# A change to a kernel

A Trainium2 kernel in Tile for eight cores. Each change is traced through the code before it is run; then its result is given, and at the end why.

## The inputs

From the reference program:

~~~python
kernel_name = 'mk_xattn_ffn_d1_seqx_r8_f7040b'
~~~

The reference program's inputs, by name, type and shape, before any split over the cores:

~~~text
x: bfloat16 [16, 128, 256]
ctx_2048: bfloat16 [16, 128, 256]
L0_xattn_Wq: bfloat16 [512, 256]
L0_xattn_Wk: bfloat16 [256, 64]
L0_xattn_Wv: bfloat16 [256, 64]
L0_xattn_Wsk: bfloat16 [256, 64]
L0_xattn_Wsv: bfloat16 [256, 64]
L0_xattn_Wo: bfloat16 [256, 256]
L0_ffn_w1: bfloat16 [1024, 256]
L0_ffn_w2: bfloat16 [256, 1024]
~~~

## The kernel

This version passes the check below.

~~~python
import ml_dtypes
import numpy as np
import concourse.bass as bass
import concourse.tile as tile
from concourse import mybir
ACT = mybir.ActivationFunctionType
ALU = mybir.AluOpType
ENG = mybir.EngineType
BF = mybir.dt.bfloat16
F16 = mybir.dt.float16
F32 = mybir.dt.float32
AX = mybir.AxisListType
EPS = 1e-5
MAGIC = 1536.0
NEG = -1.0e30
ALL = [list(range(8))]
def input_shard_spec():
    eight = ("core_a", "core_b", "hbm")
    return {
        "x": (eight, None, None),
        "ctx_2048": (eight, None, None),
        "L0_ffn_w1": (eight, None),
        "L0_ffn_w2": (None, eight),
    }
def _bias_table():
    kk = np.arange(32)[:, None]
    qq = np.arange(32)[None, :]
    def lane(delta, window):
        ok = (delta >= 0) & (delta < window)
        return delta, ok
    main = [lane(32 + qq - kk, 64), lane(32 + qq - kk, 32), lane(qq - kk, 64), lane(qq - kk, 32)]
    extra = [lane(qq - kk, 64), lane(qq - kk, 32), lane(64 + qq - kk, 64), lane(64 + qq - kk, 64)]
    out = np.zeros((128, 8, 3, 4, 32), np.float32)
    for h in range(32):
        slope = 2.0 ** (-8.0 * h / 32)
        for t, lanes in enumerate((main, main, extra)):
            for l, (delta, ok) in enumerate(lanes):
                r = 32 * ((l + (h // 4) % 2) % 4)
                out[r : r + 32, h // 4, t, h % 4] = np.where(ok, -slope * delta, NEG)
    return out.reshape(128, 3072).astype(ml_dtypes.bfloat16)
def kernel(tc, ins, outs):
    nc = tc.nc
    out = outs[0]
    x, ctxt = ins["x"], ins["ctx_2048"]
    bias_d = nc.inline_tensor(_bias_table(), name="bias_tab")
    ident_d = nc.inline_tensor(np.eye(128, dtype=np.float32).astype(ml_dtypes.bfloat16), name="ident_tab")
    gm = np.zeros((128, 4), np.float32)
    for p in range(128):
        gm[p, (p % 32) // 8] = 1.0 / np.sqrt(8.0)
    gmask_d = nc.inline_tensor(gm, name="gmask_tab")
    with (
        tc.sbuf_pool(name="const", bufs=1) as cp,
        tc.sbuf_pool(name="work", bufs=2) as wp,
        tc.sbuf_pool(name="pexp", bufs=4) as pp,
        tc.psum_pool(name="psum", bufs=1) as ps_pool,
    ):
        def bank(shape, dtype, name, b):
            return ps_pool.tile(shape, dtype, name=name, offset=2048 * b)
        xs = cp.tile([128, 2, 256], BF, name="xs")
        cs = cp.tile([128, 2, 256], BF, name="cs")
        wq = cp.tile([128, 4, 256], BF, name="wq")
        wk = cp.tile([128, 2, 2, 64], BF, name="wk")
        wv = cp.tile([128, 2, 2, 64], BF, name="wv")
        wo = cp.tile([128, 2, 256], BF, name="wo")
        woc = cp.tile([128, 2, 257], BF, name="woc")
        ws = cp.tile([128, 2, 256], BF, name="ws")
        bt = cp.tile([128, 8, 3, 128], BF, name="bt")
        idb = cp.tile([128, 128], BF, name="idb")
        idh = cp.tile([128, 128], F16, name="idh")
        gmask = cp.tile([128, 4], F32, name="gmask")
        mhalf = cp.tile([128, 4], F32, name="mhalf")
        ones = cp.tile([128, 128], F32, name="ones")
        warm = cp.tile([128, 512], BF, name="warm")
        dummy = cp.tile([128, 1], F32, name="dummy")
        wkx = cp.tile([128, 2, 2, 8, 4, 8], BF, name="wkx")
        vt = [cp.tile([128, 6, 8, 9], BF, name=f"vt{b}") for b in range(2)]
        atc = cp.tile([128, 2, 2, 128], BF, name="atc")
        atx = [cp.tile([128, 2, 128], BF, name=f"atx{b}") for b in range(2)]
        kt = [cp.tile([128, 2, 4, 2, 32], BF, name=f"kt{b}") for b in range(2)]
        kx = [cp.tile([128, 2, 3, 128], BF, name=f"kx{b}") for b in range(2)]
        qb = [cp.tile([128, 2, 4, 128], BF, name=f"qb{b}") for b in range(2)]
        pv = [bank([128, 4, 128], F32, f"pv{i}", 6 + i) for i in range(2)]
        ss = cp.tile([128, 2], F32, name="ss")
        rs = cp.tile([128, 8, 2], F32, name="rs")
        wt_mine = cp.tile([128, 4, 128], BF, name="wt_mine")
        wt = cp.tile([128, 8, 4, 128], BF, name="wt")
        mine = [cp.tile([128, 256], BF, name=f"mine{b}") for b in range(2)]
        ev = [cp.tile([128, 8, 256], BF, name=f"ev{b}") for b in range(2)]
        irms = cp.tile([128, 2], F32, name="irms")
        rms = cp.tile([128, 2], F32, name="rms")
        V, S, G, T = nc.vector, nc.scalar, nc.gpsimd, nc.tensor
        with (
            tc.manual_schedule(engines={ENG.PE, ENG.Activation, ENG.DVE, ENG.Pool, ENG.SP}),
            tc.collective(
                replica_groups=ALL, shared_outs=[rs[:], wt[:], ev[0][:], ev[1][:]], sems=4
            ) as cc,
        ):
            sem_ss, sem_wt, sem_0, sem_1 = cc.sems
            btv = bias_d[:, :].rearrange("p (h t c) -> p h t c", h=8, t=3)
            nc.sync.dma_start(out=xs[:], in_=x.rearrange("b t d -> t b d"))
            S.dma_start(out=cs[:], in_=ctxt.rearrange("b t d -> t b d"))
            nc.sync.dma_start(out=idb[:], in_=ident_d[:, :])
            S.dma_start(out=wk[:, 0], in_=ins["L0_xattn_Wsk"].rearrange("(k p) c -> p k c", p=128))
            nc.sync.dma_start(out=wk[:, 1], in_=ins["L0_xattn_Wk"].rearrange("(k p) c -> p k c", p=128))
            nc.sync.dma_start(out=wq[:], in_=ins["L0_xattn_Wq"].rearrange("(k p) c -> p k c", p=128))
            nc.sync.dma_start(out=gmask[:], in_=gmask_d[:, :])
            nc.sync.dma_start(out=bt[:, 0:2], in_=btv[:, 0:2])
            nc.sync.dma_start(out=ws[:, 0], in_=ins["L0_ffn_w1"][:, :])
            nc.sync.dma_start(
                out=ws[:, 1].rearrange("p (k f) -> p k f", k=2),
                in_=ins["L0_ffn_w2"].rearrange("(k p) f -> p k f", p=128),
            )
            nc.sync.dma_start(out=wv[:, 0], in_=ins["L0_xattn_Wsv"].rearrange("(k p) c -> p k c", p=128))
            nc.sync.dma_start(out=wv[:, 1], in_=ins["L0_xattn_Wv"].rearrange("(k p) c -> p k c", p=128))
            nc.sync.dma_start(out=bt[:, 2:8], in_=btv[:, 2:8])
            nc.sync.dma_start(out=wo[:], in_=ins["L0_xattn_Wo"].rearrange("(k p) c -> p k c", p=128))
            V.memset(warm[:].bitcast(F32), 0.0)
            V.memset(dummy[:], 0.0)
            for b in range(2):
                V.memset(pv[b][:], 0.0)
            S.activation(out=dummy[:], in_=dummy[:], func=ACT.Exp)
            G.memset(mhalf[:, 0:2], -0.5)
            G.memset(mhalf[:, 2:4], 0.5)
            G.memset(ones[:], 1.0)
            def init_v(b):
                G.memset(vt[b][:], 0.0)
                G.memset(vt[b][:, 0:3, :, 8:9], 1.0)
                for ty, lanes in ((3, (0, 1)), (4, (3,)), (5, (2,))):
                    for l in lanes:
                        G.memset(vt[b][32 * l : 32 * l + 32, ty, :, 8:9], 1.0)
            G.memset(kx[0][:], 0.0)
            init_v(0)
            def expand_k(s, eng):
                eng(
                    out=wkx[:, s].rearrange("p k h g d -> p (k h) g d"),
                    in_=wk[:, s].rearrange("p k (h d) -> p (k h) d", d=8).unsqueeze(2).broadcast_to([128, 16, 4, 8]),
                )
            expand_k(0, S.copy)
            def wake(n, bk):
                t = bank([128, 512], F32, f"wake{wake.n}", bk)
                wake.n += 1
                for _ in range(n):
                    T.matmul(t[:], warm[:, 0:128], warm[:], start=True, stop=True, skip_group_check=True)
            wake.n = 0
            wake(6, 2)
            mvs, ves, rstd, xn, xc = [], [], [], [], []
            for b in range(2):
                st = wp.tile([128, V.BN_STATS_DIM], F32, name=f"st{b}")
                mv = cp.tile([128, 3], F32, name=f"mv{b}")
                V.bn_stats(out=st[:], in_=xs[:, b])
                V.bn_aggr(out=mv[:, 0:2], in_=st[:])
                V.tensor_scalar(out=mv[:, 2:3], in0=mv[:, 1:2], scalar1=EPS, scalar2=None, op0=ALU.add)
                r = cp.tile([128, 1], F32, name=f"rstd{b}")
                G.tensor_tensor(out=r[:], in0=mv[:, 2:3], in1=mhalf[:, 0:1], op=ALU.pow)
                mvs.append(mv)
                rstd.append(r)
                xn.append(cp.tile([128, 256], BF, name=f"xn{b}"))
                xc.append(cp.tile([128, 256], F32, name=f"xc{b}"))
                if b == 0:
                    expand_k(1, G.tensor_copy)
            G.memset(kx[1][:], 0.0)
            init_v(1)
            tpc = bank([128, 4, 128], BF, "tpc", 4)
            for b in range(2):
                for c in range(2):
                    T.transpose(tpc[:, 2 * b + c], cs[:, b, c * 128 : c * 128 + 128], idb[:])
            S.copy(out=atc[:].rearrange("p b k t -> p (b k) t"), in_=tpc[:])
            wake(1, 2)
            def norm(b):
                V.tensor_scalar(
                    out=xn[b][:], in0=xs[:, b], scalar1=mvs[b][:, 0:1], scalar2=rstd[b][:, 0:1], op0=ALU.subtract, op1=ALU.mult
                )
                tp = bank([128, 2, 128], BF, f"tpx{b}", (5, 3)[b])
                for c in range(2):
                    T.transpose(tp[:, c], xn[b][:, c * 128 : c * 128 + 128], idb[:])
                V.tensor_copy(out=atx[b][:], in_=tp[:])
            def act(b, s, kc):
                return atc[:, b, kc] if s == 0 else atx[b][:, kc]
            kps, qps = {}, {}
            def proj_kq(b, ch):
                if b == 0 or ch == 0:
                    nch = 1 if b == 0 else 2
                    kt_ = bank([128, nch, 2, 128], F32, f"kp{b}{ch}", ((0, 4)[ch], 4)[b])
                    qt_ = bank([128, nch, 128], F32, f"qp{b}{ch}", ((1, 5)[ch], 5)[b])
                    for k in range(nch):
                        kps[b, ch + k] = kt_[:, k]
                        qps[b, ch + k] = qt_[:, k : k + 1]
                kp, qp = kps[b, ch], qps[b, ch]
                for s in range(2):
                    for kc in range(2):
                        T.matmul(
                            kp[:, s],
                            wkx[:, s, kc, 4 * ch : 4 * ch + 4].rearrange("p h g d -> p (h g d)"),
                            act(b, s, kc),
                            start=(kc == 0),
                            stop=(kc == 1),
                        )
                for kc in range(4):
                    T.matmul(
                        qp[:, 0], wq[:, kc, ch * 128 : ch * 128 + 128], act(b, kc // 2, kc % 2), start=(kc == 0), stop=(kc == 3)
                    )
            def evac_k(b, ch):
                S.copy(
                    out=kt[b][:, ch].rearrange("p c s k -> p s c k"),
                    in_=kps[b, ch].rearrange("p s (c k) -> p s c k", k=32),
                )
            def extra_k(b, chs):
                G.tensor_copy(out=kx[b][:, chs, 0, 0:64], in_=kt[b][:, chs, 0].rearrange("p h s k -> p h (s k)"))
                G.tensor_copy(out=kx[b][:, chs, 1, 96:128], in_=kt[b][:, chs, 0, 0])
                G.tensor_copy(out=kx[b][:, chs, 2, 64:96], in_=kt[b][:, chs, 1, 0])
            def evac_q(b, ch):
                V.tensor_tensor(
                    out=qb[b][:, ch],
                    in0=qps[b, ch].broadcast_to([128, 4, 128]),
                    in1=gmask[:].unsqueeze(2).broadcast_to([128, 4, 128]),
                    op=ALU.mult,
                )
            vps = {}
            def proj_v(b):
                vps[b] = vp = bank([128, 4, 64], F32, f"vp{b}", 5 - b)
                for i in range(4):
                    lanes = ((0, i), (1, i), (0, i + 1), (1, i + 1)) if i < 3 else ((0, 0), (1, 0), (0, 1), (0, 0))
                    for kc in range(2):
                        for l, (s, c) in enumerate(lanes):
                            T.matmul(
                                vp[32 * l : 32 * l + 32, i],
                                act(b, s, kc)[:, 32 * c : 32 * c + 32],
                                wv[:, s, kc],
                                start=(kc == 0),
                                stop=(kc == 1),
                                tile_position=(0, 32 * l),
                                skip_group_check=True,
                            )
            def evac_v(b):
                vp = vps[b]
                V.tensor_copy(out=vt[b][:, 0:3, :, 0:8], in_=vp[:, 0:3].rearrange("p i (h d) -> p i h d", d=8))
                for ty, l, n in ((3, 0, 2), (4, 3, 1), (5, 2, 1)):
                    r = slice(32 * l, 32 * l + 32 * n)
                    V.tensor_copy(out=vt[b][r, ty, :, 0:8], in_=vp[r, 3].rearrange("p (h d) -> p h d", d=8))
            pes = {}
            def scores(u):
                b, ch, jp = u // 4, (u // 2) % 2, u % 2
                ps = bank([128, 2, 512], F32, f"sc{u}", (2, 0)[u % 2])
                for jj in range(2):
                    hk = ch * 4 + jp * 2 + jj
                    for l in range(4):
                        k = 32 * ((l + jj) % 4)
                        src = bt[k : k + 32, hk]
                        T.matmul(
                            ps[32 * l : 32 * l + 32, jj],
                            idb[k : k + 32, k : k + 32],
                            bass.AP(src.tensor, src.offset, [src.ap[0], [128, 2], [128, 2], [1, 128]]),
                            start=True, stop=False, skip_group_check=True, tile_position=(k, 32 * l),
                        )
                for t in range(3):
                    for jj in range(2):
                        j = jp * 2 + jj
                        r = slice(32 * j, 32 * j + 32)
                        i = t + 1
                        T.matmul(
                            ps[:, jj, 128 * t : 128 * t + 128],
                            kt[b][r, ch, t : t + 2].rearrange("p c s k -> p (c s k)"),
                            qb[b][r, ch, :, 32 * i : 32 * i + 32],
                            start=False, stop=False, skip_group_check=True, tile_position=(32 * j, 0),
                        )
                for t, i in enumerate((0, 2, 3)):
                    for jj in range(2):
                        j = jp * 2 + jj
                        r = slice(32 * j, 32 * j + 32)
                        T.matmul(
                            ps[:, jj, 384:512],
                            kx[b][r, ch, t],
                            qb[b][r, ch, :, 32 * i : 32 * i + 32],
                            start=False, stop=(t == 2), skip_group_check=True, tile_position=(32 * j, 0),
                        )
                pe = pp.tile([128, 2, 4, 128], BF, name="pe")
                S.activation(
                    out=pe[:].rearrange("p a b c -> p (a b c)"), in_=ps[:].rearrange("p a b -> p (a b)"), func=ACT.Exp
                )
                pes[u] = pe
            def values(u0):
                b, ch = u0 // 4, (u0 // 2) % 2
                pvt = pv[ch]
                for t in range(6):
                    i = (1, 2, 3, 0, 2, 3)[t]
                    for j in range(4):
                        T.matmul(
                            pvt[32 * j : 32 * j + 9, i],
                            vt[b][:, t, ch * 4 + j],
                            pes[u0 + j // 2][:, j % 2, min(t, 3)],
                            start=(t == 0), stop=(t == 5), skip_group_check=True, tile_position=(0, 32 * j),
                        )
            ots = {}
            def finish_heads(b, ch):
                tq = wp.tile([128, 16, 32], F32, name="tq")
                V.transpose(out=tq[:].rearrange("p a b -> p (a b)"), in_=pv[ch][:].rearrange("p a b -> p (a b)"))
                rc = wp.tile([128, 16, 1], F32, name="rc")
                V.reciprocal(out=rc[:], in_=tq[:, :, 8:9])
                on = wp.tile([128, 16, 8], BF, name="on")
                V.tensor_tensor(out=on[:], in0=tq[:, :, 0:8], in1=rc[:].broadcast_to([128, 16, 8]), op=ALU.mult)
                ot = wp.tile([128, 128], BF, name=f"ot{ch}")
                V.transpose(out=ot[:], in_=on[:].rearrange("p a b -> p (a b)"))
                ots[b, ch] = ot
            def weights_sumsq():
                sq = wp.tile([128, 256], BF, name="sq")
                for w in range(2):
                    S.activation(out=sq[:], in_=ws[:, w], func=ACT.Square, accum_out=ss[:, w : w + 1])
                inc = cc.remote_dma_broadcast_einops(rs[:], ss[:], remote_sem=sem_ss, repeat="R p f -> S p R f")
                cc.wait_inc(sem_ss, inc, acquire=[rs[:]])
            ms = cp.tile([128, 2], F32, name="ms")
            def weights_scale():
                tot = wp.tile([128, 2], F32, name="tot")
                V.tensor_reduce(out=tot[:], in_=rs[:].rearrange("p r w -> p w r"), axis=AX.X, op=ALU.add)
                tp = bank([128, 2], F32, "wtot", 4)
                T.matmul(tp[:], ones[:], tot[:], start=True, stop=True)
                V.tensor_scalar(out=ms[:], in0=tp[:], scalar1=1.0 / (1024 * 256), scalar2=EPS, op0=ALU.mult, op1=ALU.max)
                G.tensor_tensor(out=rms[:], in0=ms[:], in1=mhalf[:, 0:2], op=ALU.pow)
            wf = cp.tile([128, 4, 128], F16, name="wf")
            def weights_quant():
                for w in range(2):
                    G.tensor_scalar(
                        out=wf[:, 2 * w : 2 * w + 2].rearrange("p a b -> p (a b)"), in0=ws[:, w],
                        scalar1=rms[:, w : w + 1], scalar2=MAGIC, op0=ALU.mult, op1=ALU.add,
                    )
                G.tensor_tensor(out=irms[:], in0=ms[:], in1=mhalf[:, 2:4], op=ALU.pow)
            def weights_share():
                tp = bank([128, 4, 128], F16, "wtr", 4)
                for c in range(4):
                    T.transpose(tp[:, c], wf[:, c], idh[:])
                wc = wp.tile([128, 4, 128], F16, name="wc")
                V.tensor_scalar(out=wc[:], in0=tp[:], scalar1=MAGIC + 1.0, scalar2=MAGIC - 1.0, op0=ALU.min, op1=ALU.max)
                V.tensor_scalar(out=wt_mine[:], in0=wc[:], scalar1=-MAGIC, scalar2=None, op0=ALU.add)
                inc = cc.remote_dma_broadcast_einops(
                    wt[:].rearrange("p r c f -> p r (c f)"), wt_mine[:].rearrange("p c f -> p (c f)"),
                    remote_sem=sem_wt, repeat="R p f -> S p R f",
                )
                cc.wait_inc(sem_wt, inc, acquire=[wt[:]])
            def center_wo():
                wsum = wp.tile([128, 2], F32, name="wsum")
                V.tensor_reduce(out=wsum[:], in_=wo[:], axis=AX.X, op=ALU.add)
                wneg = wp.tile([128, 2], F32, name="wneg")
                G.tensor_scalar(out=wneg[:], in0=wsum[:], scalar1=-1.0 / 256.0, scalar2=0.0, op0=ALU.mult, op1=ALU.add)
                for c in range(2):
                    G.tensor_scalar(
                        out=woc[:, c, 0:256], in0=wo[:, c], scalar1=wneg[:, c : c + 1], scalar2=1.0, op0=ALU.add, op1=ALU.mult
                    )
                    G.tensor_scalar(
                        out=woc[:, c, 256:257], in0=wneg[:, c : c + 1], scalar1=-1.0, scalar2=0.0, op0=ALU.mult, op1=ALU.add
                    )
            def center_x():
                for b in range(2):
                    nm = wp.tile([128, 1], F32, name="nm")
                    G.tensor_scalar(out=nm[:], in0=mvs[b][:, 0:1], scalar1=-1.0, scalar2=0.0, op0=ALU.mult, op1=ALU.add)
                    G.tensor_scalar(out=xc[b][:], in0=xs[:, b], scalar1=nm[:], scalar2=1.0, op0=ALU.add, op1=ALU.mult)
            st = [dict(), dict()]
            def ffn_a(b, bk):
                yp = bank([128, 257], F32, f"yp{b}", bk[0])
                for ch in range(2):
                    T.matmul(yp[:], ots[b, ch][:], woc[:, ch], start=(ch == 0), stop=(ch == 1))
                c = wp.tile([128, 256], F32, name="cx")
                sc = wp.tile([128, 4], F32, name="scal")
                V.tensor_tensor(out=c[:], in0=yp[:, 0:256], in1=xc[b][:], op=ALU.add)
                V.tensor_reduce(out=sc[:, 0:1], in_=c[:], axis=AX.X, op=ALU.max, apply_absolute_value=True)
                V.tensor_scalar(
                    out=sc[:, 1:2], in0=sc[:, 0:1], scalar1=float(EPS * np.sqrt(EPS)), scalar2=1.0 / 127.0, op0=ALU.max, op1=ALU.mult
                )
                V.reciprocal(out=sc[:, 2:3], in_=sc[:, 1:2])
                uq = wp.tile([128, 256], F16, name="uq")
                V.tensor_scalar(out=uq[:], in0=c[:], scalar1=sc[:, 2:3], scalar2=MAGIC, op0=ALU.mult, op1=ALU.add)
                tp = bank([128, 2, 128], F16, f"tpu{b}", bk[1])
                for k in range(2):
                    T.transpose(tp[:, k], uq[:, k * 128 : k * 128 + 128], idh[:])
                vs = wp.tile([128, 1], F32, name="vs")
                jk = wp.tile([128, 256], BF, name="jkv")
                S.activation(out=jk[:], in_=c[:], func=ACT.Square, accum_out=vs[:])
                m1 = wp.tile([128, 1], F32, name="m1")
                V.tensor_tensor(out=m1[:], in0=yp[:, 256:257], in1=mvs[b][:, 0:1], op=ALU.add)
                hs = wp.tile([128, 4], F32, name="hs")
                G.tensor_scalar(out=hs[:, 1:2], in0=vs[:], scalar1=1.0 / 256.0, scalar2=EPS, op0=ALU.mult, op1=ALU.add)
                G.tensor_tensor(out=hs[:, 2:3], in0=hs[:, 1:2], in1=mhalf[:, 0:1], op=ALU.pow)
                G.tensor_tensor(out=hs[:, 0:1], in0=sc[:, 1:2], in1=irms[:, 0:1], op=ALU.mult)
                G.tensor_tensor(out=hs[:, 3:4], in0=hs[:, 0:1], in1=hs[:, 2:3], op=ALU.mult)
                x1 = wp.tile([128, 256], F32, name="x1")
                G.tensor_scalar(out=x1[:], in0=c[:], scalar1=m1[:], scalar2=1.0, op0=ALU.add, op1=ALU.mult)
                st[b].update(x1=x1, hs=hs, tp=tp)
            def ffn_b(b, bk, eng):
                uqt = wp.tile([128, 2, 128], BF, name="uqt")
                if eng is V:
                    V.tensor_scalar(out=uqt[:], in0=st[b]["tp"][:], scalar1=-MAGIC, scalar2=None, op0=ALU.add)
                else:
                    S.activation(out=uqt[:], in_=st[b]["tp"][:], func=ACT.Copy, bias=-MAGIC)
                st[b]["hp"] = []
                for hf in range(2):
                    hp = bank([128, 512], F32, f"hp{b}{hf}", bk[hf])
                    for c in range(2):
                        T.matmul(hp[:], uqt[:, c], wt[:, 4 * hf : 4 * hf + 4, c], start=(c == 0), stop=(c == 1))
                    st[b]["hp"].append(hp)
            def gelu(b):
                hg = wp.tile([128, 1024], F32, name="hg")
                for hf in range(2):
                    S.activation(
                        out=hg[:, 512 * hf : 512 * hf + 512], in_=st[b]["hp"][hf][:], func=ACT.Gelu, scale=st[b]["hs"][:, 3:4]
                    )
                st[b]["hg"] = hg
            def absmax(b, fused):
                hg = st[b]["hg"]
                hm = wp.tile([128, 3], F32, name="hm")
                s2 = wp.tile([128, 3], F32, name="s2")
                if fused:
                    jk = wp.tile([128, 512], F32, name="jk")
                    V.tensor_tensor_reduce(
                        out=jk[:], in0=hg[:, 0:512], in1=hg[:, 512:1024], scale=1.0, scalar=EPS,
                        op0=ALU.abs_max, op1=ALU.max, accum_out=hm[:, 2:3],
                    )
                else:
                    for hf in range(2):
                        V.tensor_reduce(
                            out=hm[:, hf : hf + 1], in_=hg[:, 512 * hf : 512 * hf + 512], axis=AX.X, op=ALU.max,
                            apply_absolute_value=True,
                        )
                    V.tensor_scalar(out=hm[:, 2:3], in0=hm[:, 0:1], scalar1=hm[:, 1:2], scalar2=EPS, op0=ALU.max, op1=ALU.max)
                V.tensor_scalar(out=s2[:, 0:1], in0=hm[:, 2:3], scalar1=1.0 / 127.0, scalar2=None, op0=ALU.mult)
                V.reciprocal(out=s2[:, 1:2], in_=s2[:, 0:1])
                st[b]["s2"] = s2
            def requant(b, bk, parts):
                hg, s2 = st[b]["hg"], st[b]["s2"]
                hq = wp.tile([128, 1024], F16, name="hq")
                for eng, lo, hi in parts:
                    if eng is S:
                        S.activation(out=hq[:, lo:hi], in_=hg[:, lo:hi], func=ACT.Copy, scale=s2[:, 1:2], bias=MAGIC)
                    else:
                        eng.tensor_scalar(
                            out=hq[:, lo:hi], in0=hg[:, lo:hi], scalar1=s2[:, 1:2], scalar2=MAGIC, op0=ALU.mult, op1=ALU.add
                        )
                G.tensor_tensor(out=s2[:, 2:3], in0=s2[:, 0:1], in1=irms[:, 1:2], op=ALU.mult)
                tps = []
                for hf in range(2):
                    tp = bank([128, 4, 128], F16, f"tph{b}{hf}", bk[hf])
                    for f in range(4):
                        T.transpose(tp[:, f], hq[:, (4 * hf + f) * 128 : (4 * hf + f) * 128 + 128], idh[:])
                    tps.append(tp)
                st[b]["tps"] = tps
            def hq_evac(b, engs):
                st[b]["hqt"] = hqt = wp.tile([128, 8, 128], BF, name="hqt")
                for hf in range(2):
                    if engs[hf] is V:
                        V.tensor_scalar(
                            out=hqt[:, 4 * hf : 4 * hf + 4], in0=st[b]["tps"][hf][:], scalar1=-MAGIC, scalar2=None, op0=ALU.add
                        )
                    else:
                        S.activation(out=hqt[:, 4 * hf : 4 * hf + 4], in_=st[b]["tps"][hf][:], func=ACT.Copy, bias=-MAGIC)
            def ffn_c(b, bk):
                st[b]["fp"] = fp = bank([128, 256], F32, f"fp{b}", bk)
                for f in range(8):
                    T.matmul(fp[:], st[b]["hqt"][:, f], wt[:, f, 2:4], start=(f == 0), stop=(f == 7))
            def result(b):
                V.scalar_tensor_tensor(
                    out=mine[b][:], in0=st[b]["fp"][:], scalar=st[b]["s2"][:, 2:3], in1=st[b]["x1"][:], op0=ALU.mult, op1=ALU.add
                )
            ov = out.rearrange("(r b) t d -> b t r d", r=8)
            def send(b):
                sem = (sem_0, sem_1)[b]
                inc = cc.remote_dma_broadcast_einops(ev[b][:], mine[b][:], remote_sem=sem, repeat="R p f -> S p R f")
                cc.wait_inc(sem, inc, acquire=[ev[b][:]])
                nc.sync.dma_start(out=ov[b], in_=ev[b][:])
            norm(0)
            proj_kq(0, 0)
            norm(1)
            evac_k(0, 0)
            extra_k(0, slice(0, 1))
            evac_q(0, 0)
            proj_kq(0, 1)
            evac_k(0, 1)
            extra_k(0, slice(1, 2))
            evac_q(0, 1)
            weights_sumsq()
            scores(0)
            proj_kq(1, 0)
            proj_kq(1, 1)
            evac_k(1, 0)
            evac_k(1, 1)
            extra_k(1, slice(0, 2))
            scores(1)
            evac_q(1, 0)
            evac_q(1, 1)
            G.tensor_copy(out=idh[:], in_=idb[:])
            proj_v(0)
            proj_v(1)
            evac_v(0)
            scores(2)
            values(0)
            evac_v(1)
            scores(3)
            weights_scale()
            weights_quant()
            finish_heads(0, 0)
            scores(4)
            center_wo()
            weights_share()
            values(2)
            center_x()
            scores(5)
            finish_heads(0, 1)
            scores(6)
            values(4)
            ffn_a(0, (4, 5))
            finish_heads(1, 0)
            scores(7)
            ffn_b(0, (4, 5), V)
            values(6)
            gelu(0)
            finish_heads(1, 1)
            wake(2, 0)
            ffn_a(1, (0, 1))
            wake(1, 2)
            ffn_b(1, (2, 3), S)
            absmax(0, False)
            requant(0, (4, 5), ((G, 0, 512), (G, 512, 1024)))
            gelu(1)
            hq_evac(0, (S, S))
            wake(1, 2)
            ffn_c(0, 6)
            absmax(1, False)
            requant(1, (0, 1), ((V, 0, 512), (S, 512, 1024)))
            result(0)
            send(0)
            hq_evac(1, (V, S))
            ffn_c(1, 7)
            result(1)
            send(1)
~~~

## The check

Each version is built for the chip and then run in the instruction-level simulator with its race detector on. The run must end, and the outputs must be finite and agree with the reference within bounds. A version can fail by a data race, a semaphore race, a deadlock, NaN or inf, wrong values, a read of memory that it has not written, or a refusal by the build. The simulator fills memory that was never written with NaN and refuses most reads of bytes that still belong to an earlier tile. Tile gives a tile its slot at its first write; tiles of one tag take their slots in the order in which the code first writes them, while other ready work may be reordered; a deadlock over slots is found when the kernel is built.

## Change 1, to the kernel above

~~~diff
--- before.py
+++ after.py
@@ -73,13 +73,14 @@
         warm = cp.tile([128, 512], BF, name="warm")
         dummy = cp.tile([128, 1], F32, name="dummy")
         wkx = cp.tile([128, 2, 2, 8, 4, 8], BF, name="wkx")
-        vt = [cp.tile([128, 6, 8, 9], BF, name=f"vt{b}") for b in range(2)]
+        vtp = [cp.tile([128, 456], BF, name=f"vt{b}") for b in range(2)]
+        vt = [t[:, 0:432].rearrange("p (t h d) -> p t h d", t=6, h=8) for t in vtp]
         atc = cp.tile([128, 2, 2, 128], BF, name="atc")
         atx = [cp.tile([128, 2, 128], BF, name=f"atx{b}") for b in range(2)]
         kt = [cp.tile([128, 2, 4, 2, 32], BF, name=f"kt{b}") for b in range(2)]
         kx = [cp.tile([128, 2, 3, 128], BF, name=f"kx{b}") for b in range(2)]
         qb = [cp.tile([128, 2, 4, 128], BF, name=f"qb{b}") for b in range(2)]
-        pv = [bank([128, 4, 128], F32, f"pv{i}", 6 + i) for i in range(2)]
+        pv = [bank([128, 4, 128], F32, "pv0", 6), None]
         ss = cp.tile([128, 2], F32, name="ss")
         rs = cp.tile([128, 8, 2], F32, name="rs")
         wt_mine = cp.tile([128, 4, 128], BF, name="wt_mine")
@@ -116,14 +117,12 @@
             nc.sync.dma_start(out=wo[:], in_=ins["L0_xattn_Wo"].rearrange("(k p) c -> p k c", p=128))
             V.memset(warm[:].bitcast(F32), 0.0)
             V.memset(dummy[:], 0.0)
-            for b in range(2):
-                V.memset(pv[b][:], 0.0)
             S.activation(out=dummy[:], in_=dummy[:], func=ACT.Exp)
             G.memset(mhalf[:, 0:2], -0.5)
             G.memset(mhalf[:, 2:4], 0.5)
             G.memset(ones[:], 1.0)
             def init_v(b):
-                G.memset(vt[b][:], 0.0)
+                G.memset(vtp[b][:], 0.0)
                 G.memset(vt[b][:, 0:3, :, 8:9], 1.0)
                 for ty, lanes in ((3, (0, 1)), (4, (3,)), (5, (2,))):
                     for l in lanes:
@@ -180,8 +179,8 @@
             def proj_kq(b, ch):
                 if b == 0 or ch == 0:
                     nch = 1 if b == 0 else 2
-                    kt_ = bank([128, nch, 2, 128], F32, f"kp{b}{ch}", ((0, 4)[ch], 4)[b])
-                    qt_ = bank([128, nch, 128], F32, f"qp{b}{ch}", ((1, 5)[ch], 5)[b])
+                    kt_ = bank([128, nch, 2, 128], F32, f"kp{b}{ch}", ((0, 4)[ch], 7)[b])
+                    qt_ = bank([128, nch, 128], F32, f"qp{b}{ch}", ((1, 5)[ch], 4)[b])
                     for k in range(nch):
                         kps[b, ch + k] = kt_[:, k]
                         qps[b, ch + k] = qt_[:, k : k + 1]
@@ -285,8 +284,8 @@
                     i = (1, 2, 3, 0, 2, 3)[t]
                     for j in range(4):
                         T.matmul(
-                            pvt[32 * j : 32 * j + 9, i],
-                            vt[b][:, t, ch * 4 + j],
+                            pvt[32 * j : 32 * j + 32, i],
+                            vtp[b][:, 72 * t + 36 * ch + 9 * j : 72 * t + 36 * ch + 9 * j + 32],
                             pes[u0 + j // 2][:, j % 2, min(t, 3)],
                             start=(t == 0), stop=(t == 5), skip_group_check=True, tile_position=(0, 32 * j),
                         )
@@ -324,7 +323,7 @@
                     )
                 G.tensor_tensor(out=irms[:], in0=ms[:], in1=mhalf[:, 2:4], op=ALU.pow)
             def weights_share():
-                tp = bank([128, 4, 128], F16, "wtr", 4)
+                tp = bank([128, 4, 128], F16, "wtr", 5)
                 for c in range(4):
                     T.transpose(tp[:, c], wf[:, c], idh[:])
                 wc = wp.tile([128, 4, 128], F16, name="wc")
@@ -474,56 +473,55 @@
             extra_k(0, slice(1, 2))
             evac_q(0, 1)
             weights_sumsq()
+            G.tensor_copy(out=idh[:], in_=idb[:])
             scores(0)
+            scores(1)
+            weights_scale()
+            proj_v(0)
+            evac_v(0)
+            weights_quant()
+            scores(2)
             proj_kq(1, 0)
             proj_kq(1, 1)
             evac_k(1, 0)
             evac_k(1, 1)
             extra_k(1, slice(0, 2))
-            scores(1)
             evac_q(1, 0)
             evac_q(1, 1)
-            G.tensor_copy(out=idh[:], in_=idb[:])
-            proj_v(0)
+            pv[1] = bank([128, 4, 128], F32, "pv1", 7)
+            scores(3)
+            weights_share()
+            center_wo()
+            center_x()
+            scores(4)
+            values(0)
             proj_v(1)
-            evac_v(0)
-            scores(2)
-            values(0)
             evac_v(1)
-            scores(3)
-            weights_scale()
-            weights_quant()
             finish_heads(0, 0)
-            scores(4)
-            center_wo()
-            weights_share()
+            scores(5)
             values(2)
-            center_x()
-            scores(5)
             finish_heads(0, 1)
             scores(6)
+            ffn_a(0, (4, 5))
             values(4)
-            ffn_a(0, (4, 5))
-            finish_heads(1, 0)
             scores(7)
             ffn_b(0, (4, 5), V)
+            finish_heads(1, 0)
             values(6)
             gelu(0)
             finish_heads(1, 1)
-            wake(2, 0)
+            wake(4, 0)
+            absmax(0, False)
             ffn_a(1, (0, 1))
-            wake(1, 2)
+            requant(0, (4, 5), ((G, 0, 512), (G, 512, 1024)))
             ffn_b(1, (2, 3), S)
-            absmax(0, False)
-            requant(0, (4, 5), ((G, 0, 512), (G, 512, 1024)))
+            hq_evac(0, (S, S))
             gelu(1)
-            hq_evac(0, (S, S))
-            wake(1, 2)
             ffn_c(0, 6)
             absmax(1, False)
-            requant(1, (0, 1), ((V, 0, 512), (S, 512, 1024)))
             result(0)
             send(0)
+            requant(1, (0, 1), ((V, 0, 512), (S, 512, 1024)))
             hq_evac(1, (V, S))
             ffn_c(1, 7)
             result(1)
~~~

### Trace

1. Hunks in order.
 - `vtp` tiles of 456 bf16 columns replace `vt`; `vt` becomes a 4-D view of columns 0:432.
 - `pv` keeps only `pv0` (bank 6); `pv[1]` is None at first. Both PSUM memsets go.
 - `init_v` clears `vtp[b]`.
 - For b=1, `kp` moves to bank 7 and `qp` to bank 4.
 - `values` writes 32 rows per head from a 32-column slice of `vtp`.
 - `wtr` moves from bank 4 to 5.
 - The main sequence is reordered. `pv1` (bank 7) is made after `evac_q(1, 1)`, and `scores(4)` now precedes `values(0)`.

2. Bounds of the new lhsT slice `72 * t + 36 * ch + 9 * j`, length 32. First: t=0, ch=0, j=0 gives 0:32. Middle: t=3, ch=1, j=0 gives 252:284. Last: t=5, ch=1, j=3 gives 360+36+27=423, so 423:455, inside 456. The view uses t stride 72, h stride 9, d stride 1, and h=ch*4+j gives 36ch+9j, so the first nine columns are the same elements as before. bf16 at an odd element offset is element-aligned, which is what the Trainium skill's SBUF page asks of an operand start.

3. Are columns 9..31 of the slice written? They hold the next heads, the next type, or 432:455. `G.memset(vtp[b][:], 0.0)` covers all 456, and `evac_v(b)` precedes the `values` calls for that b. All finite.

4. Do the extra rows disturb results? Head j writes partitions 32j..32j+31, its own quadrant. `finish_heads` transposes 32x32 blocks, then reads `tq[:, :, 0:8]` and `tq[:, :, 8:9]` only. Columns 9..31 of `tq` hold junk that nobody reads.

5. Was the removed memset needed? Formerly rows 9..31 of each quadrant were never written by a matmul, yet the transpose reads them. Now each quadrant gets all 32 rows, and i runs over 1,2,3,0,2,3, so all four column blocks are written. Every byte of `pv` is written before the transpose.

6. Accumulation onto unwritten PSUM: at t=1, i=2 with start=False. The t=0 matmul on each quadrant has start=True, and the PSUM page says this clears the bits of the whole 2 KiB bank on that quadrant, so i=2, 3, 0 are overwritten at t=1..3 and added to at t=4, 5. All four j run t=0 before any t=1. The old bytes of `kp10` in bank 7 therefore are not added in. Even a clear across all quadrants would do no harm, since block i=1 receives no second addition.

7. `pv[1]` None: its first use is `values(2)`, after `pv[1] = bank(...)`. `finish_heads(0, 1)` is later still.

8. Banks in the new order, each tile's last reader against the next tile's first writer.
 - 0/1: kp00/qp00, evacuated before `scores(1)`; sc1, sc3, sc5, sc7, each read by its own exp; then wake, yp1/tpu1, tph10/tph11. yp1 ends in `ffn_a(1)` and tpu1 in `ffn_b(1)`, both before `requant(1)`.
 - 2/3: wakes and tpx1, then sc0, sc2, sc4, sc6, then hp10/hp11.
 - 4: tpc, kp01, wtot (read by `ms`), qp10 (read by `evac_q(1, ·)`), vp1 (read by `evac_v(1)`), yp0, hp00, tph00.
 - 5: tpx0, qp01, vp0 (read by `evac_v(0)`), wtr (read by `wc`), tpu0, hp01, tph01.
 - 6: pv0, then fp0 after `finish_heads(1, 0)`.
 - 7: kp10, pv1, fp1.
 kp10 is 2*2*128*4 = 2048 bytes, exactly one bank; qp10 is 1024. No tile starts, in code order, before its predecessor's last reader.

9. Slots of tag `pe`, bufs=4. `scores(0)`..`scores(3)` fill all four. `scores(4)` writes pe4 before `values(0)`, the last reader of pe0. Is that a cycle? The exp of `scores(4)` on ScalarE waits for TensorE to finish reading pe0. TensorE's order is the scores(4) matmuls, then `values(0)`. The scores(4) matmuls need bank 2/3 free (exp of scores(2), earlier on ScalarE) and kt1, kx1, qb1, all made earlier. `values(0)` needs pes 0 and 1 and `vt` 0, all earlier. Nothing on TensorE up to `values(0)` needs exp 4, so with per-engine order the wait ends. A cycle would need `values(0)` held behind the blocked exp of another engine; the printed code shows no such dependency.

10. Remaining slots: pe5 takes pe1's, freed by `values(0)`; pe6 comes after `values(2)`, which frees pe2 and pe3; pe7 takes the other of those two. The `tq`, `rc` and `on` tiles are consumed within their call on VectorE, and `ot0`/`ot1` have two uses each. The ffn tags have two uses with bufs=2.

11. Semaphores. Order stays ss, wt, 0, 1, one broadcast and one wait each. `weights_scale` earlier makes VectorE wait for `rs` before `evac_v(0)`; each core's send takes its own squares and does not wait for `rs`, so no cross-core cycle appears. `send(0)` ahead of `requant(1)` depends only on `result(0)`; no core's send is behind work that needs a later send.

12. The moved tail. `absmax(0)` follows `gelu(0)`. `requant(0)` uses `s2` from it and banks 4/5 after `gelu(0)`. `ffn_b(1)` uses `st[1]["tp"]` set by `ffn_a(1)`. `hq_evac(0)` has its transposes earlier on TensorE, and `gelu(1)` has `hp10`/`hp11` and `hs`. `result(0)` has fp0, `s2[:, 2:3]` and `x1`. `requant(1)` follows `absmax(1)`. `ffn_a(0)` before `values(4)` has `ots` (0,0) and (0,1), `woc` and `xc`, all earlier.

13. `idh` is copied before `weights_share`, its first reader. `wf` comes from `weights_quant`, earlier. Growth in SBUF is 64 bytes a partition per `vtp` tile, padding to 32 bytes included.

14. Weighing: no certain fault was found. The riskiest new access is the pe4 write ahead of `values(0)`; it is closed by TensorE's order, in which `values(0)` needs only pes 0 and 1. Next is the start=False write into un-memset `pv`, closed by `start=(t == 0)` on each quadrant. The forecast is a pass, with a residual risk of a slot deadlock at build.

Verdict before the run: it passes the check (chance of passing: 77 in 100).

### Result

The version passed the check.

## Why change 1 passed

A near version deadlocked:

~~~text
concourse.bass_interp.DeadlockException: Deadlock detected!
Tile kp10_385 (needed by I-387, InstMatmult from kernel.py::191) is waiting for a slot of tag 'offset=14336 bytes=2048 bufs=1 align_bytes=32' of pool 'psum' (bufs=1); all of that tag's slots are held by pv1_135.
If the tiles on a line above must be live at the same time, raise bufs= for their tag or give some of them another tag.
If tiles on the same bytes must be live at the same time, give one of them other bytes, for example with offset= or a larger ring window.
Core 0, ins I-388, InstMatmult from kernel.py::191 deadlocked waiting for instruction I-387, InstMatmult from kernel.py::191 to start in instruction I-388
[cut]
~~~

From that version to this one:

~~~diff
--- before.py
+++ after.py
@@ -74,5 +74,6 @@
         dummy = cp.tile([128, 1], F32, name="dummy")
         wkx = cp.tile([128, 2, 2, 8, 4, 8], BF, name="wkx")
-        vt = [cp.tile([128, 6, 8, 9], BF, name=f"vt{b}") for b in range(2)]
+        vtp = [cp.tile([128, 456], BF, name=f"vt{b}") for b in range(2)]
+        vt = [t[:, 0:432].rearrange("p (t h d) -> p t h d", t=6, h=8) for t in vtp]
         atc = cp.tile([128, 2, 2, 128], BF, name="atc")
         atx = [cp.tile([128, 2, 128], BF, name=f"atx{b}") for b in range(2)]
@@ -80,5 +81,5 @@
         kx = [cp.tile([128, 2, 3, 128], BF, name=f"kx{b}") for b in range(2)]
         qb = [cp.tile([128, 2, 4, 128], BF, name=f"qb{b}") for b in range(2)]
-        pv = [bank([128, 4, 128], F32, f"pv{i}", 6 + i) for i in range(2)]
+        pv = [bank([128, 4, 128], F32, "pv0", 6), None]
         ss = cp.tile([128, 2], F32, name="ss")
         rs = cp.tile([128, 8, 2], F32, name="rs")
@@ -117,6 +118,4 @@
             V.memset(warm[:].bitcast(F32), 0.0)
             V.memset(dummy[:], 0.0)
-            for b in range(2):
-                V.memset(pv[b][:], 0.0)
             S.activation(out=dummy[:], in_=dummy[:], func=ACT.Exp)
             G.memset(mhalf[:, 0:2], -0.5)
@@ -124,5 +123,5 @@
             G.memset(ones[:], 1.0)
             def init_v(b):
-                G.memset(vt[b][:], 0.0)
+                G.memset(vtp[b][:], 0.0)
                 G.memset(vt[b][:, 0:3, :, 8:9], 1.0)
                 for ty, lanes in ((3, (0, 1)), (4, (3,)), (5, (2,))):
@@ -286,6 +285,6 @@
                     for j in range(4):
                         T.matmul(
-                            pvt[32 * j : 32 * j + 9, i],
-                            vt[b][:, t, ch * 4 + j],
+                            pvt[32 * j : 32 * j + 32, i],
+                            vtp[b][:, 72 * t + 36 * ch + 9 * j : 72 * t + 36 * ch + 9 * j + 32],
                             pes[u0 + j // 2][:, j % 2, min(t, 3)],
                             start=(t == 0), stop=(t == 5), skip_group_check=True, tile_position=(0, 32 * j),
@@ -490,4 +489,5 @@
             evac_q(1, 0)
             evac_q(1, 1)
+            pv[1] = bank([128, 4, 128], F32, "pv1", 7)
             scores(3)
             weights_share()
~~~

Bank 7 was the easiest place to break. `proj_kq(1, 0)` puts `kp10` there, 2 × 2 × 128 × 4 = 2048 bytes, the whole bank, and `pv1` needs the same bytes.

Deciding rule, from the check's description and the message: Tile gives a tile its slot at its first write, and here the tag has `bufs=1`.

In the near version `V.memset(pv[b][:], 0.0)` was the first write of `pv1`, at the start. Its later accessors, the `values(2)` and `values(6)` matmuls and the transposes in `finish_heads`, come after the `kp10` matmuls in the code. The message reports just this: `kp10_385` waits for the tag at offset 14336 = 7 × 2048, held by `pv1_135`, and I-388 waits for I-387 to start.

In the passing version the memset is gone, and `pv[1] = bank([128, 4, 128], F32, "pv1", 7)` follows both `evac_k(1, ·)` calls. The first write of `pv1` is in `values(2)`, so `kp10` is finished first. Whether moving the `bank` call is itself needed was not run.

The memset could go because `pvt[32 * j : 32 * j + 32, i]` now fills all 32 rows of each head's quadrant. The 456-column `vtp`, cleared whole, keeps the 32-column operand in bounds (423 + 32 = 455) and written.

On a chip. No chip run of this version is shown, and a pass in the simulator leaves that open.

The trace in hindsight. Step 8 decided it, listing bank 7 as `kp10, pv1, fp1`, with steps 5 and 7 showing that `pv1` is first written by `values(2)`. Step 5 weighed the removed memset only as initialisation; the near run shows it would also have held the slot.

Step 6 is false in "i=2, 3, 0 are overwritten at t=1..3 and added to at t=4, 5": the order is 1, 2, 3, 0, 2, 3, so t=4 and t=5 add to i=2 and i=3, and i=0 is written once. Its conclusion stands.

The pass settles the doubts of step 9 about `pe4` and of step 14 about a slot deadlock at build.

To carry over. When a change puts a second tile on the bytes of a PSUM tile, find the first write of each, an early memset included, and check that the earlier holder's last access precedes the later tile's first write. If a memset is removed for this, check that the matmuls now write every row that is read.
